# Software-pipelined final layernorm (four output slots, normalisation moved to ScalarE) and later b1/b2 preparation in the expert phase

A Trainium2 kernel in raw Bass, reviewed for correctness before it was run.

## The reference

~~~python
import numpy as np
import jax
import jax.numpy as jnp
def _softmax(x, axis=-1):
    return jax.nn.softmax(x, axis=axis)
def _gelu(x):
    return jax.nn.gelu(x, approximate=True)
def _silu(x):
    return jax.nn.silu(x)
def _sigmoid(x):
    return jax.nn.sigmoid(x)
def _layernorm(x, axis=-1, eps=1e-05):
    m = jnp.mean(x, axis=axis, keepdims=True)
    v = jnp.var(x, axis=axis, keepdims=True)
    return (x - m) / jnp.sqrt(v + eps)
def _scatter_add(tgt, idx, src, axis=0):
    return tgt.at[idx].add(src)
def _segment_sum(src, seg, n):
    return jax.ops.segment_sum(src, seg, n)
kernel_name = 'mk_seq_postln_d1_jaxref_r4_720aa2'
def setup_inputs(seed: int=0):
    np.random.seed(seed)
    _w = jnp.asarray
    def _L0_attn_setup():
        import math
        import jax, jax.numpy as jnp
        import numpy as np
        def _expmap0(u):
            u0 = u[..., :1]
            us = u[..., 1:]
            mink = -u0 * u0 + jnp.sum(us * us, axis=-1, keepdims=True)
            nomin = jnp.sqrt(jnp.maximum(mink, 1e-08))
            r = jnp.sinh(nomin) * u / nomin
            space = r[..., 1:]
            time = jnp.sqrt(1.0 + jnp.sum(space * space, axis=-1, keepdims=True))
            return jnp.concatenate([time, space], axis=-1)
        key = jax.random.key(seed)
        B, T, E, H = (2, 256, 256, 16)
        ks = jax.random.split(key, 8)
        s = 0.02
        return {'x': jax.random.normal(ks[0], (B, T, E), jnp.float32), 'Wqkv': jax.random.normal(ks[1], (3 * E, E), jnp.float32) * s, 'bqkv': jnp.zeros((3 * E,), jnp.float32), 'Wout': jax.random.normal(ks[2], (E, E), jnp.float32) * s, 'bout': jnp.zeros((E,), jnp.float32), 'Wimp': jax.random.normal(ks[3], (1, E), jnp.float32) * s, 'bimp': jnp.zeros((1,), jnp.float32), 'Walpha': jax.random.normal(ks[4], (H, E), jnp.float32) * s, 'balpha': jnp.zeros((H,), jnp.float32), 'spike_threshold': jnp.asarray(0.5, jnp.float32), 'log_k': jnp.full((H,), 0.54, jnp.float32), 'qk_scale': jnp.asarray(0.1, jnp.float32)}
    _L0_attn_in = _L0_attn_setup()
    def _L0_ffn_setup():
        import jax, jax.numpy as jnp
        import numpy as np
        B, S, D, H, E, F, K = (2, 256, 256, 16, 8, 1024, 2)
        EPS = 1e-05
        def _layernorm(x, g, b):
            mu = jnp.mean(x, axis=-1, keepdims=True)
            var = jnp.mean(jnp.square(x - mu), axis=-1, keepdims=True)
            return (x - mu) * jax.lax.rsqrt(var + EPS) * g + b
        key = jax.random.key(seed)
        ks = jax.random.split(key, 12)
        w = lambda k, shape: jax.random.normal(k, shape, dtype=jnp.float32) * 0.02
        return {'x': jax.random.normal(ks[0], (B, S, D), dtype=jnp.float32), 'ln1_g': jnp.ones((D,), jnp.float32), 'ln1_b': jnp.zeros((D,), jnp.float32), 'ln2_g': jnp.ones((D,), jnp.float32), 'ln2_b': jnp.zeros((D,), jnp.float32), 'Wq': w(ks[1], (D, D)), 'Wk': w(ks[2], (D, D)), 'Wv': w(ks[3], (D, D)), 'Wo': w(ks[4], (D, D)), 'Wg': w(ks[5], (D, E)), 'W1': w(ks[6], (E, D, F)), 'b1': jnp.zeros((E, F), jnp.float32), 'W2': w(ks[7], (E, F, D)), 'b2': jnp.zeros((E, D), jnp.float32)}
    _L0_ffn_in = _L0_ffn_setup()
    _d = {'L0_attn_x': _L0_attn_in['x'], 'L0_attn_Wqkv': _L0_attn_in['Wqkv'], 'L0_attn_bqkv': _L0_attn_in['bqkv'], 'L0_attn_Wout': _L0_attn_in['Wout'], 'L0_attn_bout': _L0_attn_in['bout'], 'L0_attn_Wimp': _L0_attn_in['Wimp'], 'L0_attn_bimp': _L0_attn_in['bimp'], 'L0_attn_Walpha': _L0_attn_in['Walpha'], 'L0_attn_balpha': _L0_attn_in['balpha'], 'L0_attn_spike_threshold': _L0_attn_in['spike_threshold'], 'L0_attn_log_k': _L0_attn_in['log_k'], 'L0_attn_qk_scale': _L0_attn_in['qk_scale'], 'L0_ffn_ln1_g': _L0_ffn_in['ln1_g'], 'L0_ffn_ln1_b': _L0_ffn_in['ln1_b'], 'L0_ffn_ln2_g': _L0_ffn_in['ln2_g'], 'L0_ffn_ln2_b': _L0_ffn_in['ln2_b'], 'L0_ffn_Wq': _L0_ffn_in['Wq'], 'L0_ffn_Wk': _L0_ffn_in['Wk'], 'L0_ffn_Wv': _L0_ffn_in['Wv'], 'L0_ffn_Wo': _L0_ffn_in['Wo'], 'L0_ffn_Wg': _L0_ffn_in['Wg'], 'L0_ffn_W1': _L0_ffn_in['W1'], 'L0_ffn_b1': _L0_ffn_in['b1'], 'L0_ffn_W2': _L0_ffn_in['W2'], 'L0_ffn_b2': _L0_ffn_in['b2']}
    _x0 = _d['L0_attn_x']
    _d['L0_attn_x'] = jax.random.normal(jax.random.fold_in(jax.random.key(seed), 1), (8, 512, 256), dtype=_x0.dtype)
    del _x0
    return _d
def reference(L0_attn_x, L0_attn_Wqkv, L0_attn_bqkv, L0_attn_Wout, L0_attn_bout, L0_attn_Wimp, L0_attn_bimp, L0_attn_Walpha, L0_attn_balpha, L0_attn_spike_threshold, L0_attn_log_k, L0_attn_qk_scale, L0_ffn_ln1_g, L0_ffn_ln1_b, L0_ffn_ln2_g, L0_ffn_ln2_b, L0_ffn_Wq, L0_ffn_Wk, L0_ffn_Wv, L0_ffn_Wo, L0_ffn_Wg, L0_ffn_W1, L0_ffn_b1, L0_ffn_W2, L0_ffn_b2):
    def _L0_attn_ref(x, Wqkv, bqkv, Wout, bout, Wimp, bimp, Walpha, balpha, spike_threshold, log_k, qk_scale):
        import math
        import jax, jax.numpy as jnp
        import numpy as np
        def _expmap0(u):
            u0 = u[..., :1]
            us = u[..., 1:]
            mink = -u0 * u0 + jnp.sum(us * us, axis=-1, keepdims=True)
            nomin = jnp.sqrt(jnp.maximum(mink, 1e-08))
            r = jnp.sinh(nomin) * u / nomin
            space = r[..., 1:]
            time = jnp.sqrt(1.0 + jnp.sum(space * space, axis=-1, keepdims=True))
            return jnp.concatenate([time, space], axis=-1)
        B, T, C = x.shape
        H = log_k.shape[0]
        D = C // H
        importance = jax.nn.sigmoid(x @ Wimp.T + bimp)
        spikes = (importance > spike_threshold).astype(x.dtype)
        spike_mask = spikes.reshape(B, 1, T, 1)
        alpha = jax.nn.sigmoid(x @ Walpha.T + balpha)
        alpha = jnp.transpose(alpha, (0, 2, 1))[..., None]
        qkv = (x @ Wqkv.T + bqkv).reshape(B, T, 3, H, D)
        q = jnp.transpose(qkv[:, :, 0], (0, 2, 1, 3))
        k = jnp.transpose(qkv[:, :, 1], (0, 2, 1, 3))
        v = jnp.transpose(qkv[:, :, 2], (0, 2, 1, 3))
        scores_euclid = jnp.einsum('bhtd,bhsd->bhts', q, k) / math.sqrt(D)
        safe_scale = jax.nn.sigmoid(qk_scale) * 1.5
        qn = q / jnp.maximum(jnp.linalg.norm(q, axis=-1, keepdims=True), 1e-12) * safe_scale
        kn = k / jnp.maximum(jnp.linalg.norm(k, axis=-1, keepdims=True), 1e-12) * safe_scale
        q_hyp = _expmap0(qn)
        k_hyp = _expmap0(kn)
        inner = -jnp.einsum('bhti,bhsi->bhts', q_hyp[..., :1], k_hyp[..., :1]) + jnp.einsum('bhtd,bhsd->bhts', q_hyp[..., 1:], k_hyp[..., 1:])
        curv_k = (jax.nn.softplus(log_k) + 1e-06).reshape(1, H, 1, 1)
        mdot = jnp.maximum(-inner, 1.0 + 1e-06)
        dist = jnp.arccosh(mdot)
        scores_hyper = -(dist * dist) / curv_k
        scores = (1.0 - alpha) * scores_euclid + alpha * scores_hyper
        causal = jnp.tril(jnp.ones((T, T), bool))
        scores = jnp.where(causal[None, None], scores, -jnp.inf)
        attn = jax.nn.softmax(scores, axis=-1) * spike_mask
        y = jnp.einsum('bhts,bhsd->bhtd', attn, v)
        y = jnp.transpose(y, (0, 2, 1, 3)).reshape(B, T, C)
        return y @ Wout.T + bout
    def _L0_ffn_ref(x, ln1_g, ln1_b, ln2_g, ln2_b, Wq, Wk, Wv, Wo, Wg, W1, b1, W2, b2):
        import jax, jax.numpy as jnp
        import numpy as np
        B, S, D, H, E, F, K = (2, 256, 256, 16, 8, 1024, 2)
        EPS = 1e-05
        def _layernorm(x, g, b):
            mu = jnp.mean(x, axis=-1, keepdims=True)
            var = jnp.mean(jnp.square(x - mu), axis=-1, keepdims=True)
            return (x - mu) * jax.lax.rsqrt(var + EPS) * g + b
        Bb, Ss, Dd = x.shape
        Dh = Dd // H
        h = _layernorm(x, ln1_g, ln1_b)
        q = (h @ Wq).reshape(Bb, Ss, H, Dh)
        k = (h @ Wk).reshape(Bb, Ss, H, Dh)
        v = (h @ Wv).reshape(Bb, Ss, H, Dh)
        scores = jnp.einsum('bqhd,bkhd->bhqk', q, k) / jnp.sqrt(jnp.float32(Dh))
        attn = jax.nn.softmax(scores, axis=-1)
        ctx = jnp.einsum('bhqk,bkhd->bqhd', attn, v).reshape(Bb, Ss, Dd)
        x = x + ctx @ Wo
        m = _layernorm(x, ln2_g, ln2_b)
        xt = m.reshape(-1, Dd)
        T = xt.shape[0]
        probs = jax.nn.softmax(xt @ Wg, axis=-1)
        wts, idx = jax.lax.top_k(probs, K)
        wts = wts / jnp.sum(wts, axis=-1, keepdims=True)
        h1 = jax.nn.gelu(jnp.einsum('td,edf->etf', xt, W1) + b1[:, None, :])
        ye = jnp.einsum('etf,efd->etd', h1, W2) + b2[:, None, :]
        sel = ye[idx, jnp.arange(T)[:, None], :]
        moe_out = jnp.sum(wts[..., None] * sel, axis=1).reshape(Bb, Ss, Dd)
        return x + moe_out
    x = L0_attn_x
    x = _layernorm(x + _L0_attn_ref(x, L0_attn_Wqkv, L0_attn_bqkv, L0_attn_Wout, L0_attn_bout, L0_attn_Wimp, L0_attn_bimp, L0_attn_Walpha, L0_attn_balpha, L0_attn_spike_threshold, L0_attn_log_k, L0_attn_qk_scale), axis=-1)
    x = _layernorm(x + _L0_ffn_ref(x, L0_ffn_ln1_g, L0_ffn_ln1_b, L0_ffn_ln2_g, L0_ffn_ln2_b, L0_ffn_Wq, L0_ffn_Wk, L0_ffn_Wv, L0_ffn_Wo, L0_ffn_Wg, L0_ffn_W1, L0_ffn_b1, L0_ffn_W2, L0_ffn_b2), axis=-1)
    return x
_drawn_inputs = setup_inputs
def setup_inputs(seed=0):
    import zlib
    import numpy as np
    out = dict(_drawn_inputs(seed))
    spreads = {'L0_attn_bqkv': (0.0, 0.336),
     'L0_attn_bout': (0.0, 0.1),
     'L0_attn_balpha': (0.0, 0.8),
     'L0_attn_log_k': (0.5400000214576721, 0.6),
     'L0_ffn_ln1_g': (1.0, 0.6),
     'L0_ffn_ln1_b': (0.0, 0.8),
     'L0_ffn_ln2_g': (1.0, 0.6),
     'L0_ffn_ln2_b': (0.0, 1.568),
     'L0_ffn_b1': (0.0, 0.621),
     'L0_ffn_b2': (0.0, 0.62)}
    factors = {'L0_attn_Wqkv': 6.058,
     'L0_attn_Wimp': 3.079,
     'L0_attn_Walpha': 8.0,
     'L0_ffn_Wq': 8.0,
     'L0_ffn_Wk': 8.0,
     'L0_ffn_Wv': 5.623,
     'L0_ffn_Wo': 5.742}
    for name, (base, spread) in spreads.items():
        noise = np.random.default_rng([zlib.crc32(name.encode()), seed]).standard_normal(out[name].shape)
        drawn = base * np.exp(spread * noise) if base else spread * noise
        out[name] = jnp.asarray(drawn.astype(out[name].dtype))
    for name, factor in factors.items():
        out[name] = (out[name] * factor).astype(out[name].dtype)
    return out
~~~

## The kernel before

This version passed the check below.

Parts that the change does not touch are left out, as marked.

~~~python
from contextlib import ExitStack
from math import factorial, log
import concourse.bass as bass
from concourse import mybir
ALU = mybir.AluOpType
ACT = mybir.ActivationFunctionType
AX = mybir.AxisListType
F32 = mybir.dt.float32
F16 = mybir.dt.float16
BF16 = mybir.dt.bfloat16
P = 128
EPS = 1e-5
MASKED = 1e30
LOG_OFFSET = 0.92431640625
LOG_GAIN = 0.0015895932404133247
CUBIC_LIN = -410.5611091772769
CUBIC_GAIN = -0.0022214880475452344
CUBIC_BASE = 7.643709854001822
LOG_FLOOR = log(LOG_GAIN * (1.0 + 1e-6 + LOG_OFFSET))
SINH = [1.0 / factorial(2 * k + 1) for k in range(8)]
def build(nc, a, out):
    x_d = a["L0_attn_x"]
    B, T, C = x_d.shape
    H = a["L0_attn_log_k"].shape[0]
    D = C // H
    E, _, F = a["L0_ffn_W1"].shape
    NT = T // P
    N = B * NT
    CH = C // P
    FC = F // P
    HPC = H // CH
    G = 4
    NG = H // G
    R3 = 3 * D
    QKW = 2 * C
    VAI = C + H + 1
    WCOL = QKW + VAI
    W = [P * (i + 1) for i in range(NT)]
    OFF = {3: 0, 2: 512, 0: 896, 1: 1024}
    SW = sum(W)
    REGIONS = [[3], [2, 0], [1]]
# ... lines 42 to 44 left out
    ROWS = 2 * P
    SLOTS = N + E - 1
    x2_d = nc.dram_tensor("x2_scratch", [B, P, NT, C], F32, kind="Internal").ap()
    xs_d = nc.dram_tensor("rows_scratch", [2 * SLOTS, P, C], F32, kind="Internal").ap()
    ys_d = nc.dram_tensor("results_scratch", [2 * SLOTS, P, C], F32, kind="Internal").ap()
    with ExitStack() as top:
        def sem(name):
            return top.enter_context(nc.semaphore(name))
        def sb(ctx, name, shape, dt=F32):
            return ctx.enter_context(nc.sbuf_tensor(name, shape, dt))
        X = sb(top, "X", [P, N, C])
# ... lines 56 to 58 left out
        mis = top.enter_context(nc.psum_tensor("misc", [P, 512], F32))
        setup_pool = sem("setup_pool")
        passed = sem("passed")
        with ExitStack() as ctx:
            SUB = 4
            GROUPS = B * NG
            HEADS = B * H
            PERIOD = SUB * H
            STGS = 3
            NPT = 5
            NXL = 3
            NYZ = 5
            SHIFT = 64.0
            POS = {0: (0, 0), 1: (512, 0), 3: (896, 384), 2: (1024, 0)}
            WT = sb(ctx, "WT", [P, CH, WCOL])
            WOT = sb(ctx, "WOT", [P, CH, C])
# ... lines 75 to 82 left out
            XI = sb(ctx, "XI", [P, NT, C])
            XR = sb(ctx, "XRa", [P, NT, C])
            xT = sb(ctx, "xT", [P, CH, T])
            QK = sb(ctx, "QK", [P, NT, QKW])
            SQ = sb(ctx, "SQ", [P, NT, 2 * H, D])
            HY = SQ
            QE = XI
            AI = sb(ctx, "AI", [P, 2, NT, H + 1])
# ... lines 91 to 95 left out
            QF = sb(ctx, "QFa", [P, 2, T])
            HI = sb(ctx, "HI", [P, 2, T], F16)
            LO = sb(ctx, "LO", [P, 2, T], F16)
            STG = sb(ctx, "STG", [P, STGS, 4, 2, T], F16)
            VS = sb(ctx, "VSa", [P, 2, NT, H, 32])
            XL = sb(ctx, "XL", [P, NXL, SW])
            YZ = sb(ctx, "YZ", [P, NYZ, SW])
            PT = sb(ctx, "PTa", [P, NPT, SW])
            DG = sb(ctx, "DG", [P, 2, NT, P], F16)
            mn = sb(ctx, "mn", [P, 2, NT])
            yT = sb(ctx, "yTa", [P, T])
            Y = sb(ctx, "Y", [P, 2, NT, C])
            YT = xT
# ... lines 109 to 113 left out
            mP = [ctx.enter_context(nc.psum_tensor(f"mP{i}", [P, 512], F32)) for i in range(2)]
            SeP = [ctx.enter_context(nc.psum_tensor(f"SeP{i}", [P, 512], F32)) for i in range(2)]
            tP = [ctx.enter_context(nc.psum_tensor(f"tPa{i}", [P, 512], F32)) for i in range(2)]
            avP = ctx.enter_context(nc.psum_tensor("avP", [P, 512], F32))
            planes_d = nc.dram_tensor("planes_a_scratch", [2, 2, 4 * CH, P, T], F16, kind="Internal").ap()
            WL = PT[:, :, :].rearrange("p g w -> p (g w)")
            WQR = WL[:, 0:6 * C].rearrange("p (r c) -> p r c", r=6)
            WOR = WL[:, 6 * C:8 * C].rearrange("p (r c) -> p r c", r=2)
            WAR = WL[:, 8 * C:9 * C]
# ... lines 123 to 131 left out
            with nc.Block() as block:
# ... lines 133 to 139 left out
                def _(act):
                    act.dma_start(lk, a["L0_attn_log_k"].partition_broadcast(P)).then_inc(a_c_loaded, 16)
                    act.dma_start(s2[:, :], a["L0_attn_qk_scale"].partition_broadcast(P)).then_inc(a_c_loaded, 16)
                    act.dma_start(thr[:, :], a["L0_attn_spike_threshold"].partition_broadcast(P)).then_inc(a_c_loaded, 16)
                    act.dma_start(bias[:, 0:3 * C], a["L0_attn_bqkv"].partition_broadcast(P)).then_inc(a_c_loaded, 16)
                    act.dma_start(bias[:, 3 * C:3 * C + H], a["L0_attn_balpha"].partition_broadcast(P)).then_inc(a_c_loaded, 16)
                    act.dma_start(bias[:, 3 * C + H:], a["L0_attn_bimp"].partition_broadcast(P)).then_inc(a_c_loaded, 16)
                    act.dma_start(bout[:, :], a["L0_attn_bout"].partition_broadcast(P)).then_inc(a_c_loaded, 16)
                    act.wait_ge(sc_one, 1)
                    act.activation(st[:, 2, 0:H], st[:, 1, 0:H], ACT.Exp).then_inc(sc_exp, 1)
                    act.activation(sd[:, 0, 0:1], s2[:, :], ACT.Exp, scale=-1.0).then_inc(sc_exp, 1)
                    act.wait_ge(sc_one, 2)
                    act.activation(st[:, 4, 0:H], st[:, 3, 0:H], ACT.Ln).then_inc(sc_ln, 1)
# ... lines 153 to 192 left out
                def _(dve):
# ... lines 194 to 213 left out
                    for r in range(8):
                        dve.wait_ge(wt_full, r + 1)
                        dst = WT[:, :, r * P:(r + 1) * P] if r < 6 else WOT[:, :, (r - 6) * P:(r - 5) * P]
                        dve.tensor_copy(dst, mis[:, 0:C].rearrange("p (k c) -> p k c", k=CH)).then_inc(wt_free, 1)
                    dve.wait_ge(wt_full, 9)
                    dve.tensor_copy(WT[:, :, 3 * C:WCOL],
                                    mis[:, 0:32 * CH].rearrange("p (k c) -> p k c", k=CH)[:, :, 0:H + 1]).then_inc(wt_free, 1)
            x_loaded = sem("x_loaded")
            xr_loaded = sem("xr_loaded")
# ... lines 223 to 258 left out
            PIECES = [("x", 0, -72), ("x", 1, -69), ("q", 0, -66), ("q", 1, -63), ("q", 2, -60), ("q", 3, -57), ("a", 0, -54),
# ... lines 260 to 262 left out
            UNIT = {"e": 0, "k": CH, "h": 2 * CH}
            BEGIN = -84
            END = PERIOD * (B - 1) + 160
            def at_batch(n, offset):
                d = n - offset
                return d // PERIOD if d % PERIOD == 0 and 0 <= d // PERIOD < B else None
            def at_group(n, offset):
                d = n - offset
                return d // (SUB * G) if d % (SUB * G) == 0 and 0 <= d // (SUB * G) < GROUPS else None
# ... lines 272 to 290 left out
            with nc.Block() as block:
# ... lines 292 to 334 left out
                def _(pool):
                    for n in range(BEGIN, END):
# ... lines 337 to 368 left out
                        for kind, i, b in pieces(n, 2, "keh"):
# ... lines 370 to 374 left out
                            pool.wait_ge(hi_ready, u + 1)
                            pool.tensor_tensor(LO[:, u % 2, :], QF[:, u % 2, :], HI[:, u % 2, :], ALU.subtract).then_inc(lo_ready, 1)
                        b = at_batch(n, 100)
                        if b is not None:
# ... lines 379 to 388 left out
                def _(act):
                    act.preload_act_table_set("natural_log_exp_and_others")
                    for n in range(BEGIN, END):
                        s, t = n // SUB, n % SUB
                        rooted = False
                        if t < 3 and 0 <= s < HEADS:
                            rc = 3 * s + t
                            if t == 0 and s >= NXL:
                                act.wait_ge(z_ready, s - NXL + 1)
                            at = OFF[REGIONS[t][0]]
                            w = sum(W[i] for i in REGIONS[t])
                            act.wait_ge(m_full, rc + 1)
                            act.activation(XL[:, s % NXL, at:at + w], mP[rc % 2][:, 0:w], ACT.Ln, scale=-LOG_GAIN).then_inc(ln_ready, 1)
                        h = s - 5
                        if t < 3 and 0 <= h < HEADS:
# ... lines 404 to 407 left out
                            act.wait_ge(tp_full, xc + 1)
                            act.activation(PT[:, h % NPT, at:at + w], tP[xc % 2][:, 0:w], ACT.Exp, scale=-1.0).then_inc(p_ready, 1)
                        h = s - 2
                        if 0 <= h < HEADS:
                            i = NT - 1 - t
                            b, hh = h // H, h % H
                            if t == 0:
                                act.wait_ge(z_ready, h + 1)
                            w = YZ[:, h % NYZ, OFF[i]:OFF[i] + W[i]]
                            act.activation(w, w, ACT.Square, bias=gsc[:, b % 2, 1, i, hh:hh + 1],
                                           scale=gsc[:, b % 2, 0, i, hh:hh + 1]).then_inc(hyp_ready, 1)
                        g = at_group(n, SUB * 10)
                        if g is not None:
# ... lines 421 to 424 left out
                        for kind, i, b in pieces(n, 1, "xkehy"):
                            p = nth[kind, i, b]
                            act.wait_ge(pb_full, p + 1)
                            if kind == "x":
                                act.activation(xT[:, i, :], mis[:, :], ACT.Copy).then_inc(pb_out, 1)
                            elif kind == "y":
                                act.activation(YT[:, i, :], mis[:, :], ACT.Copy).then_inc(pb_out, 1)
                            else:
                                u = units[kind, i, b]
                                if u >= 2:
                                    act.wait_ge(lo_ready, u - 1)
                                act.activation(QF[:, u % 2, :], mis[:, :], ACT.Copy).then_inc(pb_out, 1)
                        b = at_batch(n, -52)
                        if b is not None:
                            act.wait_ge(pb_out, nth["a", 0, b] + 1)
                            act.activation(AI[:, 1, :, :], AI[:, 0, :, :], ACT.Exp, scale=-1.0).then_inc(ea_ready, 1)
                        b = at_batch(n, -41)
                        if b is not None:
# ... lines 443 to 446 left out
                        if b is not None:
                            act.wait_ge(var_ready, b + 1)
                            act.activation(sd[:, 0, :], mv[:, :, 1], ACT.Sqrt, bias=epsc[:, :]).then_inc(sd_ready, 1)
                            rooted = True
                        if rooted:
# ... lines 452 to 579 left out
                def _(dve):
# ... lines 581 to 589 left out
                    for n in range(BEGIN, END):
                        s, t = n // SUB, n % SUB
                        h = s - 2
                        if t == 0 and 0 <= h < HEADS:
                            dve.wait_ge(y_ready, h + 1)
                            dve.scalar_tensor_tensor(YZ[:, h % NYZ, :], YZ[:, h % NYZ, :], CUBIC_LIN, XL[:, h % NXL, :],
                                                     ALU.add, ALU.mult).then_inc(z_ready, 1)
                        h = s - 3
                        if 0 <= h < HEADS:
# ... lines 599 to 632 left out
                        for kind, i, b in pieces(n, 1, "qa") + pieces(n, 2, "vw"):
                            dve.wait_ge(pb_full, nth[kind, i, b] + 1)
                            if kind == "q":
                                if i == 0 and b >= 1:
                                    dve.wait_ge(space_ready, NT * b)
                                dve.tensor_tensor(QK[:, i, :], mis[:, :], bias[:, 0:QKW], ALU.add).then_inc(pb_out, 1)
                            elif kind == "a":
                                dve.tensor_tensor(AI[:, 0, :, :], mis[:, 0:32 * NT].rearrange("p (i c) -> p i c", i=NT)[:, :, 0:H + 1],
# ... lines 641 to 716 left out
                        if b is not None:
# ... lines 718 to 720 left out
                            chain(dve.reciprocal(rn[:, 0, :], sd[:, 0, :]))
                            dve.scalar_tensor_tensor(rn[:, 1, :], mv[:, :, 0], -1.0, rn[:, 0, :], ALU.mult, ALU.mult).then_inc(rn_ready, 1)
        LG = sb(top, "LG", [P, N, E])
        gcol = sb(top, "gcol", [P, 4, CH])
        with ExitStack() as ctx:
            NP = H // 2
            TP = 2 * NT
            PAIRS = B * NP
            GROUPS = B * NG
            TILES = PAIRS * TP
            LAG = 5 * TP
            AUG = R3 + 2
            SHIFT = 256.0
            RT = NT // 2
            WQ = sb(ctx, "WQ", [P, CH, 3 * C])
            WO = sb(ctx, "WO", [P, CH, C])
            WG = sb(ctx, "WG", [P, CH, E])
            XN = sb(ctx, "XN", [P, NT, C])
            hT = sb(ctx, "hT", [P, 2, CH, T])
            QF = sb(ctx, "QF", [P, 2 * CH, T])
            HI = sb(ctx, "HIb", [P, 2 * CH, T], F16)
            LO = sb(ctx, "LOb", [P, 2 * CH, T], F16)
            STG = sb(ctx, "STGb", [P, 2, 2, NP, T], F16)
            VS = sb(ctx, "VS", [P, 2, NT, H, 32])
            PT = sb(ctx, "PT", [P, 4, 2, NT, T])
            NM = sb(ctx, "NM", [P, 2, 2 * TP])
            NMR = sb(ctx, "NMR", [2 * TP, 2, 2, P], F16)
            nmf = sb(ctx, "nmf", [2 * TP, P])
            yT = sb(ctx, "yT", [P, T])
            Y = sb(ctx, "Yb", [P, 2, NT, C])
            rin = sb(ctx, "rinb", [P, NT, G])
            YT = sb(ctx, "YTb", [P, CH, T])
            X2 = sb(ctx, "X2", [P, NT, C])
            RS = sb(ctx, "RS", [P, NT, C])
            Z = sb(ctx, "Zb", [P, C])
# ... lines 756 to 759 left out
            shift_d = nc.dram_tensor("shift_scratch", [2, 2, 2 * TP, P], F16, kind="Internal").ap()
            planes_d = nc.dram_tensor("planes_scratch", [2, 2, 2 * CH, P, T], F16, kind="Internal").ap()
            sP = [ctx.enter_context(nc.psum_tensor(f"sP{i}", [P, 512], F32)) for i in range(2)]
            tP = [ctx.enter_context(nc.psum_tensor(f"tP{i}", [P, 512], F32)) for i in range(3)]
            avP = ctx.enter_context(nc.psum_tensor("avPb", [P, 512], F32))
            bank = [mis, ctx.enter_context(nc.psum_tensor("bankb", [P, 512], F32))]
# ... lines 766 to 801 left out
            BEGIN = slot(-15, 0)
            END = slot(NP * (B - 1) + 26, 0)
# ... lines 804 to 811 left out
            USES = [("h", 0, -11, 0), ("h", 1, -11, 4), ("q", 0, -8, 1), ("q", 1, -8, 5), ("q", 2, -7, 1), ("q", 3, -7, 5),
# ... lines 813 to 821 left out
            with nc.Block() as block:
# ... lines 823 to 876 left out
                def _(pool):
# ... lines 878 to 884 left out
                    for n in range(BEGIN, END):
# ... lines 886 to 893 left out
                        for u in range(2 * CH):
                            b = at_batch(n, -8 + u // 2, 4 + 3 * (u % 2))
                            if b is not None:
# ... lines 897 to 900 left out
                                pool.wait_ge(bhi, 4 * b + u + 1)
                                pool.tensor_tensor(LO[:, u, :], QF[:, u, :], HI[:, u, :], ALU.subtract).then_inc(blo, 1)
                        for half in range(2):
                            b = at_batch(n, 20, 4 * half)
# ... lines 905 to 921 left out
                def _(act):
                    act.wait_ge(b_loaded, 144)
                    act.wait_ge(b_set, 5)
                    for n in range(BEGIN, END):
# ... lines 926 to 939 left out
                        if b is not None:
                            act.wait_ge(var1, b + 1)
                            act.activation(sd[:, 0, :], mv[:, 0, :, 1], ACT.Sqrt, bias=epsc[:, :]).then_inc(sd1, 1)
                        b = at_batch(n, 22, 0)
                        if b is not None:
                            act.wait_ge(var2, b + 1)
                            act.activation(sd[:, 1, :], mv[:, 1, :, 1], ACT.Sqrt, bias=epsc[:, :]).then_inc(sd2, 1)
                        for kind, i, step, t in USES:
                            b = at_batch(n - 2, step, t)
# ... lines 949 to 953 left out
                            if kind == "h":
                                act.activation(hT[:, b % 2, i, :], src[:, :], ACT.Identity, scale=gcol[:, 0, i:i + 1],
                                               bias=gcol[:, 1, i:i + 1]).then_inc(bank_out, 1)
                            elif kind == "q":
                                if b >= 1:
                                    act.wait_ge(blo, 4 * (b - 1) + i + 1)
                                act.activation(QF[:, i, :], src[:, :], ACT.Copy,
                                               scale=float(D) ** -0.5 if i < CH else 1.0).then_inc(bank_out, 1)
                            elif kind == "v":
                                if b >= 2:
# ... lines 964 to 973 left out
                            elif kind == "m":
                                act.activation(YT[:, i, :], src[:, :], ACT.Identity, scale=gcol[:, 2, i:i + 1],
                                               bias=gcol[:, 3, i:i + 1]).then_inc(bank_out, 1)
                            else:
                                act.activation(LG[:, NT * b:NT * (b + 1), :].rearrange("p a e -> p (a e)"), src[:, 0:NT * E],
# ... lines 979 to 1082 left out
                def _(dve):
# ... lines 1084 to 1096 left out
                    for n in range(BEGIN, END):
# ... lines 1098 to 1107 left out
                        if g is not None:
# ... lines 1109 to 1112 left out
                            chain(dve.tensor_copy(NMR[:, g % 2, 0, :], nmf[:, :]))
                            dve.tensor_tensor(NMR[:, g % 2, 1, :], nmf[:, :], NMR[:, g % 2, 0, :], ALU.subtract).then_inc(nmr_done, 1)
                        g = at_group(n, 8, 4)
                        if g is not None:
# ... lines 1117 to 1149 left out
        with ExitStack() as ctx:
            SCALE = 128.0
            STGW = 4
            CHUNKS = 2 * E
            PER_E = CH * F
# ... lines 1155 to 1157 left out
            with ExitStack() as early:
                HS = sb(early, "HS", [P, 2, F])
                HT = sb(early, "HT", [P, 2, F])
            W2L = sb(ctx, "W2L", [P, E * PER_E], F16)
            B1T = sb(ctx, "B1T", [P, E * FC])
            B2S = sb(ctx, "B2S", [3, E * C], BF16)
            tri = sb(ctx, "tri", [P, P], BF16)
            ones = sb(ctx, "ones", [P, P], BF16)
            selb = sb(ctx, "selb", [P, N * E], BF16)
            KEYS = N // 2
            keys = sb(ctx, "keys", [P, KEYS])
            tilen = sb(ctx, "tilen", [P, SLOTS])
            intsc = sb(ctx, "intsc", [P, KEYS + SLOTS], mybir.dt.int32)
            idx = sb(ctx, "idx", [P, 2, N], mybir.dt.uint32)
            expert = sb(ctx, "expert", [P, SLOTS], mybir.dt.int32)
            gate = sb(ctx, "gate", [P, 2, N])
            bst = sb(ctx, "bstc", [P, 6])
            mv = sb(ctx, "mvc", [P, 2, 2])
            sd = sb(ctx, "sdc", [P, 2, 2])
            XH = sb(ctx, "XH", [P, 2, CH, ROWS], F16)
            XLO = sb(ctx, "XLO", [P, 2, CH, ROWS], F16)
            b2f = sb(ctx, "b2f", [P, 2, 16])
            bp = sb(ctx, "bp", [P, 3, 16], BF16)
            b1f = sb(ctx, "b1f", [E * FC, P])
            with ExitStack() as early:
                STW = sb(early, "STW", [P, STGW, PER_E])
            H32 = sb(ctx, "H32", [P, 4, 2, ROWS])
            HH = sb(ctx, "HH", [P, 2, FC, ROWS], F16)
            HL = sb(ctx, "HL", [P, 2, FC, ROWS], F16)
            hP = [ctx.enter_context(nc.psum_tensor(f"hP{i}", [P, 512], F32)) for i in range(4)]
            yP = [ctx.enter_context(nc.psum_tensor(f"yP{i}", [P, 512], F32)) for i in range(2)]
# ... lines 1189 to 1193 left out
            XS = X[:, 0:4, :].rearrange("p (s h) c -> p s h c", s=2)
            YS = X[:, 4:8, :].rearrange("p (s h) c -> p s h c", s=2)
            RG = 4
            Y1 = X[:, 8:8 + RG, :]
            Y2 = X[:, 12:12 + RG, :]
            XB = X[:, 16:16 + RG, :]
            ZO = X[:, 20:22, :]
            XT = X[:, 24:26, :]
            w_loaded = [sem(f"w_loaded{i}") for i in range(STGW)]
            w_hi = sem("w_hi")
            w_lo = sem("w_lo")
            b1_loaded = sem("b1_loaded")
            b1_turned = sem("b1_turned")
            b1_ready = sem("b1_ready")
            b2_loaded = sem("b2_loaded")
            b2_moved = sem("b2_moved")
            cst = sem("cst")
# ... lines 1211 to 1226 left out
            ys_stored = [sem(f"ys_stored{i}") for i in range(2)]
            gathered = [sem(f"gathered{i}") for i in range(RG)]
            xb_loaded = [sem(f"xb_loaded{i}") for i in range(RG)]
            z_ready = sem("z_ready")
            var3 = sem("var3")
            sd3 = sem("sd3")
            o_ready = sem("o_ready")
            o_stored = [sem(f"o_stored{i}") for i in range(2)]
            dve_c = sem("dve_c")
            LOOPS = (SLOTS - 3) // 2
            assert SLOTS == 2 * LOOPS + 3
            def planes(c):
                hi, lo = (W1H, W1L) if c < E else (W2H, W2L)
                e = c % E
                return hi[:, e * PER_E:(e + 1) * PER_E], lo[:, e * PER_E:(e + 1) * PER_E]
            with nc.Block() as block:
                @block.sync
                def _(sp):
                    sp.dma_start(b1f[:, :], a["L0_ffn_b1"].rearrange("e (k p) -> (e k) p", p=P)).then_inc(b1_loaded, 16)
                    sp.dma_start(b2f[:, 0, :], a["L0_ffn_b2"].rearrange("e f -> (e f)").rearrange("(p j) -> p j", p=P)).then_inc(b2_loaded, 16)
                    def load_w(c):
                        if c >= STGW:
                            sp.wait_ge(w_lo, c - STGW + 1)
                        e = c % E
                        if c < E:
                            src = a["L0_ffn_W1"][e].rearrange("(k p) f -> p k f", p=P)
                            dst = STW[:, c % STGW, :].rearrange("p (k f) -> p k f", f=F)
                        else:
                            src = a["L0_ffn_W2"][e].rearrange("(k p) c -> p k c", p=P)
                            dst = STW[:, c % STGW, :].rearrange("p (k c) -> p k c", c=C)
                        sp.dma_start(dst, src).then_inc(w_loaded[c % STGW], 16)
                    for c in range(STGW):
                        load_w(c)
                    sp.wait_ge(parts_ready, 3)
                    for r in range(3):
                        sp.dma_start(B2S[r:r + 1, :], bp[:, r, :]).then_inc(b2_moved, 16)
                    for c in range(STGW, CHUNKS):
                        load_w(c)
                    sp.wait_ge(scattered, 16 * 2 * N)
                    def load(at, s, turned):
                        sp.wait_ge(xt_full, turned)
                        sp.dma_start(XS[:, s, :, :], xs_d[bass.ds(at, 2)].rearrange("h p c -> p h c")).then_inc(xs_loaded[s], 16)
                    def store(at, s, done):
                        sp.wait_ge(ys_ready, done)
# ... lines 1271 to 1279 left out
                    for j in range(last, SLOTS):
                        store(2 * j, j % 2, j + 3)
                    for n in range(N):
                        if n >= RG:
                            sp.wait_ge(z_ready, n - RG + 1)
                        sp.dma_start(XB[:, n % RG, :], x2_d[n // NT, :, n % NT, :]).then_inc(xb_loaded[n % RG], 16)
                        if n >= 2:
                            sp.wait_ge(o_ready, n - 1)
                            sp.dma_start(out_t[(n - 2) // NT, :, (n - 2) % NT, :], ZO[:, n % 2, :]).then_inc(o_stored[n % 2], 16)
                    for n in range(N - 2, N):
                        sp.wait_ge(o_ready, n + 1)
                        sp.dma_start(out_t[n // NT, :, n % NT, :], ZO[:, n % 2, :]).then_inc(o_stored[n % 2], 16)
                    for s in range(2):
                        sp.wait_ge(o_stored[s], 16 * N // 2)
                @block.gpsimd
                def _(pool):
                    pool.memset(tri[:, :], 1.0).then_inc(cst, 1)
                    pool.memset(ones[:, :], 1.0).then_inc(cst, 1)
                    pool.iota(intsc[:, 0:KEYS], pattern=[[ROWS, KEYS]], base=0, channel_multiplier=0).then_inc(cst, 1)
                    pool.iota(intsc[:, KEYS:KEYS + SLOTS], pattern=[[1, SLOTS]], base=0, channel_multiplier=0).then_inc(cst, 1)
# ... lines 1300 to 1312 left out
                    for n in range(N):
                        if n >= RG:
                            pool.wait_ge(z_ready, n - RG + 1)
                        for k, dst in enumerate((Y1, Y2)):
                            pool.indirect_dma_start(out=dst[:, n % RG, :], out_offset=None,
                                                    in_=ys_d.rearrange("s p c -> (s p) c"),
                                                    in_offset=bass.IndirectOffsetOnAxis(ap=idx[:, k, n:n + 1], axis=0)).then_inc(gathered[n % RG], 16)
                @block.scalar
                def _(act):
                    act.wait_ge(lg_off, 1)
                    act.activation(tmp[1], tmp[0], ACT.Exp).then_inc(lg_exp, 1)
                    for c in range(CHUNKS):
                        act.wait_ge(w_loaded[c % STGW], 16 * (c // STGW + 1))
                        act.activation(planes(c)[0], STW[:, c % STGW, :], ACT.Copy, scale=SCALE).then_inc(w_hi, 1)
                    def turned(s, full, free):
                        act.wait_ge(xt_full, full)
# ... lines 1329 to 1345 left out
                    act.wait_ge(idx_ready, 1)
                    act.wait_ge(b1_ready, 1)
                    turned(0, 3, 1)
                    turned(1, 4, 2)
# ... lines 1350 to 1352 left out
                            gelu(expert_of(2 * q + (s + 1)), 8 * q + (4 * s + 13), 8 * q + (4 * s + 5))
                            turned(s, 2 * q + (s + 5), 2 * q + (s + 3))
                    last = 2 * LOOPS
                    gelu(expert_of(last + 1), 4 * last + 13, 4 * last + 5)
                    turned(0, last + 5, last + 3)
                    gelu(expert_of(last + 2), 4 * last + 17, 4 * last + 9)
                    for n in range(N):
                        act.wait_ge(var3, n + 1)
                        act.activation(sd[:, n % 2, 0:1], mv[:, n % 2, 1:2], ACT.Sqrt, bias=epsc[:, :]).then_inc(sd3, 1)
                @block.tensor
                def _(pe):
                    pe.wait_ge(cst, 7)
                    pe.wait_ge(b1_loaded, 16)
                    pe.transpose(mis[:, 0:E * FC], b1f[:, :], ident[0:E * FC, 0:E * FC]).then_inc(b1_turned, 1)
                    pe.wait_ge(sel_ready, 1)
                    pe.matmul(hP[0][:, 0:N * E], tri[:, :], selb[:, :], start=True, stop=True)
                    pe.matmul(hP[1][:, 0:N * E], ones[:, :], selb[:, :], start=True, stop=True).then_inc(rank_full, 1)
                    pe.wait_ge(idx_ready, 1)
                    pe.wait_ge(b2_moved, 48)
                    pe.wait_ge(b1_ready, 1)
                    pe.wait_ge(w_lo, CHUNKS)
                    def turn(s, loads, free):
                        pe.wait_ge(xs_loaded[s], loads)
# ... lines 1376 to 1427 left out
                def _(dve):
                    step = [0]
                    def chain(ins):
                        step[0] += 1
                        ins.then_inc(dve_c, 1)
                        dve.wait_ge(dve_c, step[0])
                    dve.sem_inc(xt_full, 2)
                    dve.sem_inc(xh_ready, 1)
                    dve.sem_inc(h_full, 8)
                    dve.sem_inc(hl_ready, 4)
                    dve.sem_inc(y_full, 2)
                    dve.sem_inc(ys_ready, 2)
                    dve.sem_inc(ys_stored[0], 16)
                    dve.sem_inc(ys_stored[1], 16)
                    def over_e(v):
                        return v.unsqueeze(2).broadcast_to([P, N, E])
                    dve.wait_ge(b2_loaded, 16)
                    rest = b2f[:, 1, :]
                    chain(dve.tensor_scalar(b2f[:, 0, :], b2f[:, 0, :], SCALE, None, ALU.mult))
                    chain(dve.tensor_copy(bp[:, 0, :], b2f[:, 0, :]))
                    dve.sem_inc(parts_ready, 1)
                    chain(dve.tensor_tensor(rest, b2f[:, 0, :], bp[:, 0, :], ALU.subtract))
                    chain(dve.tensor_copy(bp[:, 1, :], rest))
                    dve.sem_inc(parts_ready, 1)
                    chain(dve.tensor_tensor(rest, rest, bp[:, 1, :], ALU.subtract))
                    chain(dve.tensor_copy(bp[:, 2, :], rest))
                    dve.sem_inc(parts_ready, 1)
                    dve.wait_ge(b1_turned, 1)
                    dve.tensor_copy(B1T[:, :], mis[:, 0:E * FC]).then_inc(b1_ready, 1)
                    chain(dve.tensor_reduce(vec[0], LG[:, :, :], AX.X, ALU.max))
                    dve.tensor_tensor(tmp[0], LG[:, :, :], over_e(vec[0]), ALU.subtract).then_inc(lg_off, 1)
                    dve.wait_ge(lg_exp, 1)
                    chain(dve.tensor_reduce(vec[1], tmp[1], AX.X, ALU.add))
                    chain(dve.reciprocal(vec[2], vec[1]))
                    chain(dve.tensor_tensor(tmp[2], tmp[1], over_e(vec[2]), ALU.mult))
                    def prefix(src, bufs, n, at):
# ... lines 1464 to 1496 left out
                    chain(dve.tensor_tensor(ev[4], tinc, ev[1], ALU.subtract))
                    chain(dve.tensor_tensor(tmp[3], inc, tot, ALU.subtract))
                    chain(dve.tensor_tensor(tmp[4], hP[0][:, 0:N * E].rearrange("p (n e) -> p n e", e=E), tmp[3], ALU.add))
                    chain(dve.scalar_tensor_tensor(tmp[7], ev[4].unsqueeze(1).broadcast_to([P, N, E]), float(ROWS), tmp[4],
# ... lines 1501 to 1505 left out
                    chain(dve.tensor_tensor(cmp_s, tilen[:, :].unsqueeze(2).broadcast_to([P, SLOTS, E]),
                                            ev[4].unsqueeze(1).broadcast_to([P, SLOTS, E]), ALU.is_ge))
                    count = HT[:, 1, E * SLOTS:E * SLOTS + SLOTS]
                    chain(dve.tensor_reduce(count, cmp_s, AX.X, ALU.add))
                    chain(dve.tensor_scalar(expert[:, :], count, -1.0, None, ALU.add))
                    dve.sem_inc(idx_ready, 1)
                    for c in range(CHUNKS):
                        hi, lo = planes(c)
                        dve.wait_ge(w_hi, c + 1)
                        dve.scalar_tensor_tensor(lo, STW[:, c % STGW, :], SCALE, hi, ALU.mult, ALU.subtract).then_inc(w_lo, 1)
                    mid = sem("dve_mid")
                    dve.sem_inc(mid, 1)
                    def split_x(s, out, done, order):
                        dve.wait_ge(xt_out, out)
                        dve.wait_ge(h_full, done)
                        dve.tensor_copy(XH[:, s, :, :], XT[:, :, :]).then_inc(mid, 1)
                        dve.wait_ge(mid, order)
                        dve.tensor_tensor(XLO[:, s, :, :], XT[:, :, :], XH[:, s, :, :], ALU.subtract).then_inc(xh_ready, 1)
                    def split_h(s, out, done, order):
                        dve.wait_ge(y_full, done)
                        for b in range(4):
# ... lines 1527 to 1529 left out
                            dve.tensor_tensor(HL[:, s, 2 * b:2 * b + 2, :], H32[:, b, :, :], HH[:, s, 2 * b:2 * b + 2, :],
                                              ALU.subtract).then_inc(hl_ready, 1)
                    def result(s, full, stored):
                        dve.wait_ge(y_full, full)
                        dve.wait_ge(ys_stored[s], stored)
                        dve.tensor_scalar(YS[:, s, :, :].rearrange("p h c -> p (h c)"), yP[s][:, :], 1.0 / SCALE, None, ALU.mult).then_inc(ys_ready, 1)
                    split_x(0, 1, 4, 2)
                    split_x(1, 2, 8, 3)
# ... lines 1538 to 1544 left out
                    split_h(1, 4 * last + 5, last + 2, 5 * last + 8)
                    split_x(0, last + 3, 4 * last + 12, 5 * last + 12)
                    result(0, last + 3, 16 * LOOPS + 16)
                    split_h(0, 4 * last + 9, last + 3, 5 * last + 13)
                    result(1, last + 4, 16 * LOOPS + 16)
                    result(0, last + 5, 16 * LOOPS + 32)
                    for n in range(N):
                        z = Y1[:, n % RG, :]
                        dve.wait_ge(gathered[n % RG], 32 * (n // RG + 1))
                        dve.wait_ge(xb_loaded[n % RG], 16 * (n // RG + 1))
                        chain(dve.scalar_tensor_tensor(XB[:, n % RG, :], z, gate[:, 0, n:n + 1], XB[:, n % RG, :], ALU.mult, ALU.add))
                        if n >= 2:
                            dve.wait_ge(o_stored[n % 2], 16 * (n // 2))
                        chain(dve.scalar_tensor_tensor(ZO[:, n % 2, :], Y2[:, n % RG, :], gate[:, 1, n:n + 1], XB[:, n % RG, :],
                                                       ALU.mult, ALU.add))
                        dve.sem_inc(z_ready, 1)
                        chain(dve.bn_stats(bst[:, :], ZO[:, n % 2, :]))
                        dve.bn_aggr(mv[:, n % 2, :], bst[:, :]).then_inc(var3, 1)
                        dve.wait_ge(var3, n + 1)
                        dve.wait_ge(sd3, n + 1)
                        chain(dve.reciprocal(sd[:, n % 2, 1:2], sd[:, n % 2, 0:1]))
                        dve.tensor_scalar(ZO[:, n % 2, :], ZO[:, n % 2, :], mv[:, n % 2, 0:1], sd[:, n % 2, 1:2],
                                          ALU.subtract, ALU.mult).then_inc(o_ready, 1)
def kernel(**inputs):
    import numpy as np
    import concourse.bacc as bacc
    from concourse.bass_utils import run_bass_kernel_spmd
    nc = bacc.Bacc("TRN2", target_bir_lowering=False, num_devices=1)
    arrays, args = {}, {}
    for name, value in inputs.items():
# ... lines 1575 to 1578 left out
        args[name] = nc.dram_tensor(f"in_{name}", v.shape, mybir.dt.from_np(v.dtype), kind="ExternalInput").ap()
    shape = inputs["L0_attn_x"].shape
    out = nc.dram_tensor("out_x", shape, F32, kind="ExternalOutput").ap()
# ... lines 1582 to 1584 left out
~~~

## The change

The final combine-and-layernorm loop of the expert phase is software-pipelined. VectorE forms tile n while the reciprocal and offset of tile n-1 are slotted between its dependent steps, and ScalarE applies the normalisation as `Identity` with a per-partition scale and bias. ZO grows from two slots to four, so stores trail by three tiles. The b1/b2 preparation moves behind the routing arithmetic, so row indices are ready sooner, and the SP queue issues all weight loads before the B2S copies.

~~~diff
--- before.py
+++ after.py
@@ -1172,9 +1172,9 @@
             expert = sb(ctx, "expert", [P, SLOTS], mybir.dt.int32)
             gate = sb(ctx, "gate", [P, 2, N])
             bst = sb(ctx, "bstc", [P, 6])
             mv = sb(ctx, "mvc", [P, 2, 2])
-            sd = sb(ctx, "sdc", [P, 2, 2])
+            sd = sb(ctx, "sdc", [P, 2, 3])
             XH = sb(ctx, "XH", [P, 2, CH, ROWS], F16)
             XLO = sb(ctx, "XLO", [P, 2, CH, ROWS], F16)
             b2f = sb(ctx, "b2f", [P, 2, 16])
             bp = sb(ctx, "bp", [P, 3, 16], BF16)
@@ -1196,9 +1196,9 @@
             RG = 4
             Y1 = X[:, 8:8 + RG, :]
             Y2 = X[:, 12:12 + RG, :]
             XB = X[:, 16:16 + RG, :]
-            ZO = X[:, 20:22, :]
+            ZO = X[:, 20:24, :]
             XT = X[:, 24:26, :]
             w_loaded = [sem(f"w_loaded{i}") for i in range(STGW)]
             w_hi = sem("w_hi")
             w_lo = sem("w_lo")
@@ -1230,9 +1230,13 @@
             z_ready = sem("z_ready")
             var3 = sem("var3")
             sd3 = sem("sd3")
             o_ready = sem("o_ready")
-            o_stored = [sem(f"o_stored{i}") for i in range(2)]
+            o_stored = [sem(f"o_stored{i}") for i in range(4)]
+            z_first = sem("z_first")
+            z_done = sem("z_done")
+            inv_done = sem("inv_done")
+            scale_ready = sem("scale_ready")
             dve_c = sem("dve_c")
             LOOPS = (SLOTS - 3) // 2
             assert SLOTS == 2 * LOOPS + 3
             def planes(c):
@@ -1256,13 +1260,13 @@
                             dst = STW[:, c % STGW, :].rearrange("p (k c) -> p k c", c=C)
                         sp.dma_start(dst, src).then_inc(w_loaded[c % STGW], 16)
                     for c in range(STGW):
                         load_w(c)
+                    for c in range(STGW, CHUNKS):
+                        load_w(c)
                     sp.wait_ge(parts_ready, 3)
                     for r in range(3):
                         sp.dma_start(B2S[r:r + 1, :], bp[:, r, :]).then_inc(b2_moved, 16)
-                    for c in range(STGW, CHUNKS):
-                        load_w(c)
                     sp.wait_ge(scattered, 16 * 2 * N)
                     def load(at, s, turned):
                         sp.wait_ge(xt_full, turned)
                         sp.dma_start(XS[:, s, :, :], xs_d[bass.ds(at, 2)].rearrange("h p c -> p h c")).then_inc(xs_loaded[s], 16)
@@ -1282,16 +1286,16 @@
                     for n in range(N):
                         if n >= RG:
                             sp.wait_ge(z_ready, n - RG + 1)
                         sp.dma_start(XB[:, n % RG, :], x2_d[n // NT, :, n % NT, :]).then_inc(xb_loaded[n % RG], 16)
-                        if n >= 2:
-                            sp.wait_ge(o_ready, n - 1)
-                            sp.dma_start(out_t[(n - 2) // NT, :, (n - 2) % NT, :], ZO[:, n % 2, :]).then_inc(o_stored[n % 2], 16)
-                    for n in range(N - 2, N):
+                        if n >= 3:
+                            sp.wait_ge(o_ready, n - 2)
+                            sp.dma_start(out_t[(n - 3) // NT, :, (n - 3) % NT, :], ZO[:, (n - 3) % 4, :]).then_inc(o_stored[(n - 3) % 4], 16)
+                    for n in range(N - 3, N):
                         sp.wait_ge(o_ready, n + 1)
-                        sp.dma_start(out_t[n // NT, :, n % NT, :], ZO[:, n % 2, :]).then_inc(o_stored[n % 2], 16)
-                    for s in range(2):
-                        sp.wait_ge(o_stored[s], 16 * N // 2)
+                        sp.dma_start(out_t[n // NT, :, n % NT, :], ZO[:, n % 4, :]).then_inc(o_stored[n % 4], 16)
+                    for s in range(4):
+                        sp.wait_ge(o_stored[s], 16 * N // 4)
                 @block.gpsimd
                 def _(pool):
                     pool.memset(tri[:, :], 1.0).then_inc(cst, 1)
                     pool.memset(ones[:, :], 1.0).then_inc(cst, 1)
@@ -1355,11 +1359,18 @@
                     last = 2 * LOOPS
                     gelu(expert_of(last + 1), 4 * last + 13, 4 * last + 5)
                     turned(0, last + 5, last + 3)
                     gelu(expert_of(last + 2), 4 * last + 17, 4 * last + 9)
+                    def normal(n):
+                        act.wait_ge(scale_ready, n + 1)
+                        act.activation(ZO[:, n % 4, :], ZO[:, n % 4, :], ACT.Identity, scale=sd[:, n % 2, 1:2],
+                                       bias=sd[:, n % 2, 2:3]).then_inc(o_ready, 1)
                     for n in range(N):
                         act.wait_ge(var3, n + 1)
                         act.activation(sd[:, n % 2, 0:1], mv[:, n % 2, 1:2], ACT.Sqrt, bias=epsc[:, :]).then_inc(sd3, 1)
+                        if n >= 1:
+                            normal(n - 1)
+                    normal(N - 1)
                 @block.tensor
                 def _(pe):
                     pe.wait_ge(cst, 7)
                     pe.wait_ge(b1_loaded, 16)
@@ -1440,21 +1451,8 @@
                     dve.sem_inc(ys_stored[0], 16)
                     dve.sem_inc(ys_stored[1], 16)
                     def over_e(v):
                         return v.unsqueeze(2).broadcast_to([P, N, E])
-                    dve.wait_ge(b2_loaded, 16)
-                    rest = b2f[:, 1, :]
-                    chain(dve.tensor_scalar(b2f[:, 0, :], b2f[:, 0, :], SCALE, None, ALU.mult))
-                    chain(dve.tensor_copy(bp[:, 0, :], b2f[:, 0, :]))
-                    dve.sem_inc(parts_ready, 1)
-                    chain(dve.tensor_tensor(rest, b2f[:, 0, :], bp[:, 0, :], ALU.subtract))
-                    chain(dve.tensor_copy(bp[:, 1, :], rest))
-                    dve.sem_inc(parts_ready, 1)
-                    chain(dve.tensor_tensor(rest, rest, bp[:, 1, :], ALU.subtract))
-                    chain(dve.tensor_copy(bp[:, 2, :], rest))
-                    dve.sem_inc(parts_ready, 1)
-                    dve.wait_ge(b1_turned, 1)
-                    dve.tensor_copy(B1T[:, :], mis[:, 0:E * FC]).then_inc(b1_ready, 1)
                     chain(dve.tensor_reduce(vec[0], LG[:, :, :], AX.X, ALU.max))
                     dve.tensor_tensor(tmp[0], LG[:, :, :], over_e(vec[0]), ALU.subtract).then_inc(lg_off, 1)
                     dve.wait_ge(lg_exp, 1)
                     chain(dve.tensor_reduce(vec[1], tmp[1], AX.X, ALU.add))
@@ -1508,8 +1506,21 @@
                     count = HT[:, 1, E * SLOTS:E * SLOTS + SLOTS]
                     chain(dve.tensor_reduce(count, cmp_s, AX.X, ALU.add))
                     chain(dve.tensor_scalar(expert[:, :], count, -1.0, None, ALU.add))
                     dve.sem_inc(idx_ready, 1)
+                    dve.wait_ge(b2_loaded, 16)
+                    rest = b2f[:, 1, :]
+                    chain(dve.tensor_scalar(b2f[:, 0, :], b2f[:, 0, :], SCALE, None, ALU.mult))
+                    chain(dve.tensor_copy(bp[:, 0, :], b2f[:, 0, :]))
+                    dve.sem_inc(parts_ready, 1)
+                    chain(dve.tensor_tensor(rest, b2f[:, 0, :], bp[:, 0, :], ALU.subtract))
+                    chain(dve.tensor_copy(bp[:, 1, :], rest))
+                    dve.sem_inc(parts_ready, 1)
+                    chain(dve.tensor_tensor(rest, rest, bp[:, 1, :], ALU.subtract))
+                    chain(dve.tensor_copy(bp[:, 2, :], rest))
+                    dve.sem_inc(parts_ready, 1)
+                    dve.wait_ge(b1_turned, 1)
+                    dve.tensor_copy(B1T[:, :], mis[:, 0:E * FC]).then_inc(b1_ready, 1)
                     for c in range(CHUNKS):
                         hi, lo = planes(c)
                         dve.wait_ge(w_hi, c + 1)
                         dve.scalar_tensor_tensor(lo, STW[:, c % STGW, :], SCALE, hi, ALU.mult, ALU.subtract).then_inc(w_lo, 1)
@@ -1547,25 +1558,38 @@
                     result(0, last + 3, 16 * LOOPS + 16)
                     split_h(0, 4 * last + 9, last + 3, 5 * last + 13)
                     result(1, last + 4, 16 * LOOPS + 16)
                     result(0, last + 5, 16 * LOOPS + 32)
+                    def invert(n):
+                        dve.wait_ge(sd3, n + 1)
+                        dve.reciprocal(sd[:, n % 2, 1:2], sd[:, n % 2, 0:1]).then_inc(inv_done, 1)
+                    def offset(n):
+                        dve.wait_ge(inv_done, n + 1)
+                        dve.scalar_tensor_tensor(sd[:, n % 2, 2:3], mv[:, n % 2, 0:1], -1.0, sd[:, n % 2, 1:2],
+                                                 ALU.mult, ALU.mult).then_inc(scale_ready, 1)
                     for n in range(N):
                         z = Y1[:, n % RG, :]
                         dve.wait_ge(gathered[n % RG], 32 * (n // RG + 1))
                         dve.wait_ge(xb_loaded[n % RG], 16 * (n // RG + 1))
-                        chain(dve.scalar_tensor_tensor(XB[:, n % RG, :], z, gate[:, 0, n:n + 1], XB[:, n % RG, :], ALU.mult, ALU.add))
+                        dve.scalar_tensor_tensor(XB[:, n % RG, :], z, gate[:, 0, n:n + 1], XB[:, n % RG, :],
+                                                 ALU.mult, ALU.add).then_inc(z_first, 1)
+                        if n >= 1:
+                            invert(n - 1)
+                        if n >= 4:
+                            dve.wait_ge(o_stored[n % 4], 16 * (n // 4))
+                        dve.wait_ge(z_first, n + 1)
+                        dve.scalar_tensor_tensor(ZO[:, n % 4, :], Y2[:, n % RG, :], gate[:, 1, n:n + 1], XB[:, n % RG, :],
+                                                 ALU.mult, ALU.add).then_inc(z_ready, 1)
+                        if n >= 1:
+                            offset(n - 1)
+                        dve.wait_ge(z_ready, n + 1)
+                        dve.bn_stats(bst[:, :], ZO[:, n % 4, :]).then_inc(z_done, 1)
+                        dve.wait_ge(z_done, n + 1)
                         if n >= 2:
-                            dve.wait_ge(o_stored[n % 2], 16 * (n // 2))
-                        chain(dve.scalar_tensor_tensor(ZO[:, n % 2, :], Y2[:, n % RG, :], gate[:, 1, n:n + 1], XB[:, n % RG, :],
-                                                       ALU.mult, ALU.add))
-                        dve.sem_inc(z_ready, 1)
-                        chain(dve.bn_stats(bst[:, :], ZO[:, n % 2, :]))
+                            dve.wait_ge(sd3, n - 1)
                         dve.bn_aggr(mv[:, n % 2, :], bst[:, :]).then_inc(var3, 1)
-                        dve.wait_ge(var3, n + 1)
-                        dve.wait_ge(sd3, n + 1)
-                        chain(dve.reciprocal(sd[:, n % 2, 1:2], sd[:, n % 2, 0:1]))
-                        dve.tensor_scalar(ZO[:, n % 2, :], ZO[:, n % 2, :], mv[:, n % 2, 0:1], sd[:, n % 2, 1:2],
-                                          ALU.subtract, ALU.mult).then_inc(o_ready, 1)
+                    invert(N - 1)
+                    offset(N - 1)
 def kernel(**inputs):
     import numpy as np
     import concourse.bacc as bacc
     from concourse.bass_utils import run_bass_kernel_spmd
~~~

## The check

The check is the build for the chip, then a run in the instruction-level simulator with its race detector on. The run must end, and the outputs must be finite and agree with the reference within bounds. The ways it can end:

A. it passes
B. a data race: two accesses to the same memory (SBUF, PSUM or DRAM) that nothing orders, a PSUM bank conflict among them
C. a semaphore race: a wait that different increments can meet, or an increment or clear that is not ordered with a wait and can change what the wait sees
D. deadlock or hang: instructions wait on each other for ever, whether the build finds the cycle, the simulator stops, or the run times out
E. NaN or inf turns up in an output or on the way
F. wrong values: finite, but they differ from the reference by more than the check allows
G. a read of memory that was never written or still holds another tile's data, or an access out of bounds
H. the build refuses the kernel: no space, an operand or instruction that the hardware rules do not allow, or a check of the builder such as low-precision accumulation
I. the chip stops the program with an error

## The review, before the run

Sizes: N=32, NT=4, RG=4, E=8, CHUNKS=16, STGW=4, SLOTS=39.

**Moved b1/b2 block.**
- SP now runs `load_w(4..15)` before `sp.wait_ge(parts_ready, 3)`. The largest wait is w_lo >= 12. Besides the routing's own waits, none of which is on a weight load, VectorE needs only `b2_loaded` (issued at SP's start) and `b1_turned` to reach the w_lo loop, so there is no cycle.
- PE transposes b1 into `mis`, then writes only hP[0] and hP[1] until `b1_ready`. `mis` therefore survives until the late copy, and no bank is shared meanwhile.
- The old early wait on `b1_turned` also carried `pe.wait_ge(cst, 7)`, which covers Pool's constants. Routing now runs before that wait. `tilen` is used after hP[0] is read. The omitted lines presumably compare `keys` with counts from hP[1]. Both need `rank_full`, which PE raises after the same cst wait, so the order survives.
- HS/HT share space with W2L, which is written only from chunk 8, after routing. B1T, b2f and bp lie outside both reused regions.

**Tail, buffer by buffer.**
- XB, Y1, Y2: refills wait for z_ready >= n-3. That increment is on tile n-4's second combine, which itself waited `z_first`, so both readers are finished.
- ZO[n%4]: VectorE waits `o_stored[n % 4]` >= 16*(n//4). Tile 4 needs 16, which is tile 0's store. bn_stats finishes (`z_done`) before offset raises scale_ready, so the in-place `Identity` cannot overtake it. X[:, 22:24] does not overlap XT at 24:26. Its earlier scatter reads are ordered through `scattered` and the expert loop, as for slots 20 and 21.
- bst is single. bn_stats(n) follows invert(n-1), which waited sd3 >= n. That sqrt had waited for bn_aggr(n-1).
- mv[n%2]: sqrt(n-2) is closed by sd3. offset(n-2) is an earlier read on the same engine, with later VectorE completions waited for in between.
- sd[n%2,0]: sqrt(n) waits var3 >= n+1. VectorE had by then waited inv_done >= n-1, so the reciprocal of n-2 has read it.
- sd[n%2,1:3]: invert(n) and offset(n) overwrite what normal(n-2) reads. The link is sd3 >= n+1 from sqrt(n), which ScalarE issues after normal(n-2). This relies on ScalarE completing in order. The Trainium skill page on PSUM calls its queue strict FIFO. The kernel already relies on the same rule on PE, where `rank_full` on the second matmul covers the first. This place deserves the least trust.
- Read-after-write on VectorE: `z_first`, `z_ready`, `z_done` and `inv_done` each stand between writer and reader.

**Counts.**
- Each of the four `o_stored` gets 8 stores, 128, and the last wait is 16*32//4 = 128. The main loop stores tiles 0..28 and the tail stores 29..31. The o_ready waits of n-2 and n+1 match.
- A slot's next store cannot be issued before VectorE has seen its previous one, so no semaphore is shared by two stores in flight.
- Every new semaphore has one incrementing engine and 32 increments.

**Progress.** VectorE at tile n needs sqrt(n-1). ScalarE reaches that after normal(n-3), which needs offset(n-3) from VectorE's tile n-2. SP at tile n has waited o_ready >= n-3, so normal(n-4), fed by tile n-3. Every edge points backwards. The end closes with invert(31), offset(31), normal(31).

**Numerics and rules.** z*rstd - mean*rstd in fp32 is harmless here. `Identity` with [P,1] scale and bias is already used in the attention phase of the FFN. The new sd[..,2] is written before it is read.

**Space.** sd grows by 8 bytes. The visible phase total is near 209.6 kB against about 213 kB usable. Six semaphores are added, and an estimate from the visible code stays below the 256 on the core, of which some are reserved.

Chances: A 83%, B 7%, C 2%, D 2%, E 0.5%, F 2%, G 1%, H 2%, I 0.5%.

Forecast: A

## The result

The version passed the check. It also gave the right result on a Trainium2 chip.

## Which parts matter

Each of these was run through the same check:

- the change without its part at lines 1263 to 1293 (from `for c in range(STGW, CHUNKS):`) of the kernel before: failed with a data race ("RaceCondition: Single-core race (core 0) / WRITE(STW) without proper synchronization with prior op READ(STW) which is Activation instruction #2136, but this WRITE is only synchronized with Activation instructions through #2135. The current op is SDMA packets on HWDGE queue of SP (qSPDynamicHW) engines 0,1,2,3,4,5,6,7,8,9,10,11,12,13,14,15 (#1035 on engine 0). / Prior Instruction I-23310 : ACT Activation wait:S[w_loaded0]>=64 out=[dt.float16@W2H_set+8192:[[16384, 128], [1, 2048]]] in=[dt.float32@STW_set:[[8192, 128], [1, 2048]], 0, 128, 0] func=Activation")
- the change without its part at lines 1444 to 1512 (from `dve.wait_ge(b2_loaded, 16)`) of the kernel before: passed the check
- the change without its part at lines 1551 to 1567 (from `for n in range(N):`) of the kernel before: deadlocked ("DeadlockException: Deadlock detected! / simulate(): machine quiescent with 19 timeline(s) still parked — deadlock: /   core 0 I-22719: parked on SemWait { wait: SyncWait { sync_type: semaphore, id: 229, ant_name: Some("o_ready"), wait_mode: sem_ge_imm, wait_value: Some(3), wait_reg: None }, receive_overhead_ns: 0 }")

## Why

**Rotation of the tail.** SP, ScalarE and VectorE were changed together. With the old VectorE loop put back (lines 1551 to 1567), the kernel deadlocked, and the counts give the stop.
- ScalarE trip 1 issues sqrt(1), then `normal(0)`, whose `act.wait_ge(scale_ready, n + 1)` needs 1. sqrt(2) stands after it in code order.
- The old VectorE loop never raises `scale_ready`. Its tiles 0 and 1 bring o_ready to 2. At tile 2 it passes `o_stored` and raises var3 to 3, then waits for sd3 >= 3, which is sqrt(2). Any `offset` could only come after that loop.
- SP stores tile 0 in trip 3 and tile 1 in trip 4. In trip 5 it waits for o_ready >= 3, the value in the message.

In the new loop `offset(n - 1)` stands before tile n's `bn_aggr`. Tile n waits for sqrt(n-1), which ScalarE reaches after normal(n-3). That needs offset(n-3), from VectorE's trip n-2. So the chain leads back to an earlier VectorE trip; the waits within one trip, such as sqrt(n) on tile n's `bn_aggr`, are on instructions that need nothing later.

**Reuse of `sd`.** `invert(n)` and `offset(n)` overwrite the columns that `normal(n-2)` reads. ScalarE issues normal(n-2) in trip n-1 and sqrt(n) in trip n. `dve.wait_ge(sd3, n + 1)` in `invert(n)` therefore covers both if ScalarE completes in order. The race detector accepted this.

**VectorE read after write.** `z_first`, `z_ready`, `z_done` and `inv_done` each separate a writer from its reader. The Trainium skill's page "VectorE: DVE Perf Modes" reports stale reads where a VectorE instruction uses, without a semaphore, what the instruction just before it wrote. Dropping `dve.wait_ge(inv_done, n + 1)` would expose the closing `offset(N - 1)` to that, since it directly follows `invert(N - 1)` (not run); inside the loop the second combine stands between the two.

**ZO and its stores.** Tile n reuses the slot of tile n-4 after `dve.wait_ge(o_stored[n % 4], 16 * (n // 4))`. Each of the four semaphores gets 8 stores, 128 in all, equal to the final 16*32//4. Keeping 16*32//2 = 256 there would hang SP (not run).

**Weight loads.** The run without lines 1263 to 1293 needs care. Counting from the hunk header, old line 1263 is the removed `for c in range(STGW, CHUNKS):`, while the inserted copy stands before line 1260. Leaving out that part thus appears to leave both loops in, so chunks 4 to 15 load twice. The message fits.
- w_loaded0 >= 64 is chunk 12, in slot 0, and W2H offset 8192 is 4*2048.
- The first pass ends with load_w(15), which waits for w_lo >= 12 and so covers ScalarE only through chunk 11.
- The repeated load_w(4) waits for only w_lo >= 1, then writes slot 0, which chunk 12's read may still need.

In the real change the last load of slot 0 is chunk 12, so no such write exists. The run shows that a load here is only as well ordered as the highest `w_lo` count that SP has waited for by then. It stops before the tail and says nothing of the store rewrite.

**Moved b1/b2 block.** Putting it back at its old place (lines 1444 to 1512) also passed. The SP loads wait only on `w_lo`, which VectorE can raise in either placement, and the B2S copies still follow `sp.wait_ge(parts_ready, 3)`.

**Not settled.** No run removes one wait of the new loop, undoes the ScalarE part alone, or restores only the old SP store loop. The reuse of X slots 22 and 23 was tested only within the two versions that passed, the whole change and the one with the b1/b2 block put back.

## On a chip

This version gave the right result on a Trainium2 chip, as stated with the result. That leaves little open beyond other timings: the `sd` reuse rests on ScalarE finishing in order, which the skill's PSUM page supports by calling that queue strict FIFO. No run shown isolates it.

## The review in hindsight

The forecast of A was right. The deciding steps were the chain for `sd[n%2,1:3]` ("The link is sd3 >= n+1 from sqrt(n), which ScalarE issues after normal(n-2)") and the progress argument that "Every edge points backwards". The deadlocked run agrees with the second: once the old VectorE loop withholds `scale_ready`, ScalarE cannot reach sqrt(2), and SP parks at the count that the trips predict.

The "no cycle" conclusion for the moved b1/b2 block agrees with the pass in both placements. For the SP queue, the review counted the largest `w_lo` wait as 12. That same number explains why the race message reports synchronisation only as far as one instruction before chunk 12's read.

Naming in-order completion on ScalarE as the least trusted place was reasonable. The whole version passed with it, but no run tests it alone. One count is loose: "Every new semaphore has one incrementing engine and 32 increments" does not hold for the added `o_stored` semaphores, which get 8 stores each, as the review itself counts two lines earlier. No flaw that bears on the outcome is visible in the review.

## What to carry to other kernels

When a loop is pipelined across engines, write out for each engine which trip raises a semaphore and which trip waits for it. Check the engines' rewrites against each other: one old loop among new ones deadlocked here within a few tiles. A count-based guard on a staging slot protects one pass over that slot, so a repeated load with a small count can race with the last reader. When reading a run with a part left out, check first which lines it really restores.
